# A change to a kernel

A Trainium2 kernel in raw Bass. Each change is traced through the code before it is run; then its result is given, and at the end why.

## The inputs

From the reference program:

~~~python
kernel_name = 'mk_early_fusion_d1_tok_img512_r4_da2184'
~~~

The reference program's inputs, by name, type and shape:

~~~text
x: float32 [16, 3, 224, 224]
txt: float32 [16, 128, 128]
L0_tok_W: float32 [128, 2352]
L0_tok_b: float32 [128]
L0_tok_class_token: float32 [1, 128]
L0_tok_pos_embed: float32 [65, 128]
L0_attn_Wqk: float32 [128, 256]
L0_attn_bqk: float32 [256]
L0_attn_lepe_w: float32 [128, 1, 3]
L0_attn_lepe_b: float32 [128]
L0_ffn_gate_w: float32 [8, 128]
L0_ffn_biases: float32 [8]
L0_ffn_w1: float32 [8, 128, 256]
L0_ffn_w3: float32 [8, 128, 256]
L0_ffn_w2: float32 [8, 256, 128]
L0_ffn_sw1: float32 [128, 256]
L0_ffn_sw3: float32 [128, 256]
L0_ffn_sw2: float32 [256, 128]
~~~

## The kernel

This version passes the check below. Parts that the changes do not touch are left out, as marked.

~~~python
import numpy as np
import concourse.bass as bass
from concourse import mybir
from contextlib import ExitStack
F32 = mybir.dt.float32
F32R = mybir.dt.float32r
BF16 = mybir.dt.bfloat16
I32 = mybir.dt.int32
U32 = mybir.dt.uint32
ALU = mybir.AluOpType
ACT = mybir.ActivationFunctionType
AX = mybir.AxisListType
P = 128
B, CH, IMG, GRID = 16, 3, 224, 8
PATCH = IMG // GRID
IN_D = CH * PATCH * PATCH
KB = IN_D // P
KR = IN_D - KB * P
D = 128
NP_, NT = GRID * GRID, 128
SEQ = 1 + NP_ + NT
NTOK = B * SEQ
H, HD = 8, 16
G = B // 2
LN_EPS, Z_EPS = 1e-5, 1e-6
E, HID = 8, 256
J = 3 * G + 1
CLS = J - 1
# ... lines 29 to 36 stand in the diff
FIRST_AT = {a: i for i, (a, _) in enumerate(FIRST)}
assert TILES % U == 0 and U % SLOTS == 0 and CAP >= NTOK + P and CAP % 256 == 0
# ... lines 39 to 43 left out
C_BASE = C_RANK + E
C_ONES = C_BASE + E
# ... lines 46 to 53 stand in the diff
    c[:, C_ID:C_ID + P] = np.eye(P)
    c[:, C_TRI:C_TRI + P] = np.triu(np.ones((P, P)), 1)
# ... lines 56 to 60 left out
    for half, at in enumerate((1 + np.arange(P) // 2, 1 + NP_ + np.arange(P))):
# ... lines 62 to 68 left out
    c[1::2, C_HALF + 1] = 1.0
    c[:, C_HALF + 2] = 1.0
# ... lines 71 to 88 stand in the diff
            return ctx.enter_context(nc.sbuf_tensor(name, shape, dt))
        def pb(name):
            return ctx.enter_context(nc.psum_tensor(name, [P, 512], F32))
        def sem(name):
            return ctx.enter_context(nc.semaphore(name))
        def sems(name, n):
# ... lines 95 to 101 stand in the diff
        gate_sb = cols[:, 4:4 + E]
        posb = sb("posb", [P, D])
# ... lines 104 to 112 left out
        ones_b = sb("ones_b", [P, P], BF16)
# ... lines 114 to 123 left out
        hrow = sb("hrow", [P, J, D])
# ... lines 125 to 144 left out
        x2T = sb("x2T", [P, J * P])
        xcls = sb("xcls", [B, D])
        xclsT = sb("xclsT", [P, B])
        ex_c, ft_c = sb("ex_c", [B, 2 * D]), sb("ft_c", [B, 2 * D])
# ... lines 149 to 155 stand in the diff
        ix8 = sb("ix8", [P, J, 8], U32)
        pick = sb("pick", [P, J, 2, E])
# ... lines 158 to 173 stand in the diff
        tf = sb("tf", [P, E])
        te = sb("te", [P, E])
# ... lines 176 to 181 stand in the diff
        xd = sb("xd", [P, J, 2, ROW])
        sh_s = [sb(f"sh_s{m}", [P, 3 * P]) for m in range(2)]
        sh_h = [sb(f"sh_h{m}", [P, 3 * P]) for m in range(2)]
        xs_all = sb("xs_all", [P, U, ROW])
        xs = [xs_all[:, u] for u in range(U)]
        pad = xs_all[:, 0]
# ... lines 188 to 192 left out
        hs, hm = ([att[:, i, u, :] for u in range(2)] for i in range(2))
# ... lines 194 to 203 stand in the diff
        x_loaded, txt_loaded = sems("x_loaded", 2), sems("txt_loaded", 3)
        ones_set, turns_set, pad_set, ids_ready = sem("ones_set"), sem("turns_set"), sem("pad_set"), sem("ids_ready")
        chain = sem("chain")
        small_set, bq_done = sem("small_set"), sem("bq_done")
# ... lines 208 to 223 left out
        den_done, num_done, zl_done, zr_done, ot_done = (
            sem(n) for n in ("den_done", "num_done", "zl_done", "zr_done", "ot_done"))
        lc_done, tap_done, hl_done, s_done = sem("lc_done"), sem("tap_done"), sem("hl_done"), sem("s_done")
        sr_done, h2_done = sem("sr_done"), sem("h2_done")
        bs2, st2_done, lv2_done, rs2_done, nm2_done, x2_done = (
# ... lines 229 to 238 stand in the diff
        xs_loaded = sems("xs_loaded", U)
        tx_done, xsT_done, up_done, silu_done, hm_done, th_done, hmT_done, dn_done, ys_done = (
# ... lines 241 to 248 stand in the diff
                eng.wait_ge(s, value)
        def tiles_of(g):
            return list(range(3 * g, 3 * g + 3)) + ([CLS] if g == G - 1 else [])
        def rows_of(j):
            return B if j == CLS else P
# ... lines 254 to 259 left out
        def up_banks(c, m):
            return [(5, 7), (2, 1), (4, 0)][(2 * c + m + (2 if c > EARLY else 0)) % 3]
        SH = G + 1
# ... lines 263 to 271 stand in the diff
            return (u - back) % SLOTS
# ... lines 273 to 280 left out
        def out_views(c):
            a, b = CHUNKS[c]
            if a == CLS:
                return [(out.rearrange("(b s) d -> b s d", s=SEQ)[:, 0, :], hrow[0:B, CLS, :])]
            g0, g1 = a // 3, b // 3
            o = out.rearrange("(g b s) d -> s b g d", b=2, s=SEQ)
            h = hrow[:, a:b, :].rearrange("p (g t) d -> p t g d", t=3)
            views = [(o[1 + NP_:SEQ, i, g0:g1, :], h[:, 1 + i]) for i in range(2)]
            return views + [(o[1:1 + NP_, :, g, :], hrow[:, 3 * g, :]) for g in range(g0, g1)]
        @block.sync
        def _(sp):
# ... lines 292 to 301 left out
            for g in range(1, G):
# ... lines 303 to 306 left out
                if g == 1:
                    texts = txt[4:B].rearrange("(g b) t d -> t g b d", b=2)
                    rows = hrow[:, 6:CLS, :].rearrange("p (g t) d -> p g t d", t=3)
# ... lines 310 to 318 left out
            def loaded_values(name, ap, n, low, high):
# ... lines 320 to 364 stand in the diff
            act.dma_start(cls_in[:, 0, :], cls[:, :].broadcast_to([B, D])).then_inc(s_cls, 16)
            act.dma_start(cls_in[:, 1, :], pos[0:1, :].broadcast_to([B, D])).then_inc(s_cls, 16)
            act.dma_start(cst[:], consts[:, :]).then_inc(s_cst, 16)
# ... lines 368 to 385 left out
            def columns1(g):
                act.wait_ge(xt_turned, g + 1)
                after(act, hl_done, g - 1)
                nc.scalar.copy(xT[g % 2][:, 2:2 * SEQ], bank[2][:, 0:2 * (SEQ - 1)]).then_inc(xT_done, 1)
            def scores(g):
# ... lines 391 to 396 stand in the diff
                A(ex[:, 0:2, :], bank[0][:].rearrange("p (t c) -> p t c", t=2), ACT.Exp, bias=-1.0).then_inc(exa_done, 1)
            def exps_rest(g):
                act.wait_ge(qkb_done, g + 1)
                A(ex[:, 2, :], bank[1][:, 0:2 * D], ACT.Exp, bias=-1.0).then_inc(exb_done, 1)
# ... lines 401 to 471 left out
            def round_w13(e):
                part = slice(e * 2 * HID, (e + 1) * 2 * HID)
                nc.scalar.copy(w13_h[:, part], w13_flat[:, part]).then_inc(wh_done, 1)
            for i in range(-1, G - 1):
                if i == 0:
                    act.wait_ge(cls_pe, C_QKT)
                    for k in range(2):
                        nc.scalar.copy(qq[:, k, 0, :], bank[6][:, 32:34]).then_inc(cls_act, 1)
                    nc.scalar.copy(kc[:], bank[6][:, 64:65]).then_inc(cls_act, 1)
                if i >= 1:
                    inverse(i - 1)
# ... lines 483 to 490 stand in the diff
                    if i < 2:
# ... lines 492 to 506 left out
                if i >= 0:
# ... lines 508 to 513 stand in the diff
                    inverse_log(i)
            def shared_silu(c, m):
                n = shared_cols(c)[1]
                act.wait_ge(sh_up, 2 * c + m + 1)
                after(act, sh_mul, 2 * c - 1 + m)
                A(sh_s[m][:, 0:n], bank[up_banks(c, m)[0]][:, 0:n], ACT.Silu).then_inc(sh_act, 1)
            act.wait_ge(s_wexp, 96)
# ... lines 521 to 527 stand in the diff
            by_turns(G - 1)
            round_w13(2)
# ... lines 530 to 540 left out
            nc.scalar.copy(s_col[:].rearrange("p (g b) -> p g b", b=2), s_all[:, :, 0:2]).then_inc(s_done, 1)
# ... lines 542 to 547 stand in the diff
                last = A(lv2[0:rows, at], mv2[0:rows, at, 1], ACT.Ln, bias=LN_EPS)
# ... lines 549 to 557 left out
            round_w13(4)
            act.wait_ge(nm2_done, G)
# ... lines 560 to 577 stand in the diff
            shared_silu(4, 1)
            shared_silu(5, 0)
# ... lines 580 to 588 stand in the diff
                after(act, hm_done[slot(u, 2)], turns(n, u, 2))
                A(hs[q][:], bank[2 + q][:, 0:HID], ACT.Silu).then_inc(silu_done[at], 1)
            def turned(n, u):
                at, q = slot(u, 1), (u - 1) % 2
                act.wait_ge(th_done[at], turns(n, u, 1))
                after(act, dn_done[slot(u, 3)], turns(n, u, 3))
                nc.scalar.copy(hmT[q][:], bank[4 + q][:, 0:HID].rearrange("p (m t) -> p m t", m=2)).then_inc(hmT_done[at], 1)
# ... lines 596 to 603 stand in the diff
                if exists(n, u, 1):
                    turned(n, u)
# ... lines 606 to 635 stand in the diff
                    src = cst[:, at + HD * min(t, 1):at + HD * min(t, 1) + HD]
                    nc.gpsimd.tensor_copy(table[:, t, :].rearrange("p (h d) -> p h d", d=HD),
                                          src.rearrange("p (h d) -> p h d", h=1).broadcast_to([P, 2 * H, HD])
# ... lines 639 to 649 stand in the diff
                if g == G - 1:
                    pool.wait_ge(twice_done, len(tiles_of(g)))
                for j in tiles_of(g):
                    rows = rows_of(j)
                    for k in range(2):
# ... lines 655 to 670 stand in the diff
            steps = [0]
            def then(ins):
                steps[0] += 1
                ins.then_inc(chain, 1)
                dve.wait_ge(chain, steps[0])
# ... lines 676 to 756 left out
            def second_rows(g):
                dve.wait_ge(sr_done, g + 1)
                at = slice(3 * g, 3 * g + 3)
                V.tensor_tensor(hrow[:, at, :], bank[3][:, 0:3 * D].rearrange("p (t d) -> p t d", t=3), hrow[:, at, :],
                                ALU.add).then_inc(h2_done, 1)
# ... lines 762 to 770 stand in the diff
                dve.wait_ge(sc_done, g + 1)
                then(V.tensor_tensor(scb[:, a:b, :], sc[:, a:b, :],
# ... lines 773 to 780 stand in the diff
                then(last)
                then(V.tensor_tensor(pick[:, a:b], cst[:, C_CHOICE:C_CHOICE + E].rearrange("p (o k e) -> p o k e", o=1, k=1)
# ... lines 783 to 789 left out
                first = 0 if g > 0 else 1
# ... lines 791 to 793 left out
            def positions(g):
# ... lines 795 to 797 left out
                V.tensor_tensor(prod[:, a:b], pick[:, a:b],
# ... lines 799 to 809 stand in the diff
            V.memset(sc[:], 0.0).then_inc(small_set, 1)
            V.memset(ones_b[:], 1.0).then_inc(small_set, 1)
# ... lines 812 to 847 left out
            for i in range(G - 1):
# ... lines 849 to 864 left out
                elu_rest(i)
# ... lines 866 to 871 stand in the diff
                if i == 1:
# ... lines 873 to 883 left out
            def shared_mul(c, m):
                n = shared_cols(c)[1]
                dve.wait_ge(sh_act, 2 * c + m + 1)
                if m == 0 and c != EARLY:
                    after(dve, sh_down, c - 1 if c == EARLY + 1 else c)
                V.tensor_tensor(hidden_of(c, m)[:, 0:n], sh_s[m][:, 0:n], bank[up_banks(c, m)[1]][:, 0:n], ALU.mult
                                ).then_inc(sh_mul, 1)
            def shared_add(c):
                dve.wait_ge(sh_down, c + 1)
                if c < G:
                    V.tensor_tensor(hrow[:, 3 * c:3 * c + 3, :], bank[3][:, 0:3 * D].rearrange("p (t d) -> p t d", t=3),
                                    hrow[:, 3 * c:3 * c + 3, :], ALU.add).then_inc(sh_add, 1)
                else:
                    V.tensor_tensor(hrow[0:B, CLS, :], bank[3][0:B, 0:D], hrow[0:B, CLS, :], ALU.add).then_inc(sh_add, 1)
            def remainder_w13(e):
                dve.wait_ge(wh_done, e + 1)
                part = slice(e * 2 * HID, (e + 1) * 2 * HID)
# ... lines 901 to 914 left out
            heads(G - 1)
# ... lines 916 to 921 stand in the diff
            mixed(G - 1)
# ... lines 923 to 936 left out
            for rows, at in ((P, slice(3 * (G - 1), CLS)), (B, slice(CLS, J))):
# ... lines 938 to 943 stand in the diff
                rows = rows_of(j)
# ... lines 945 to 949 left out
            shared_mul(2, 1)
# ... lines 951 to 956 stand in the diff
            shared_mul(3, 0)
# ... lines 958 to 960 left out
            then(V.tensor_scalar(ti[:, 1, :], ti[:, 0, :], 7, None, ALU.arith_shift_right))
# ... lines 962 to 976 stand in the diff
            tile_no, tile_row = cst[:, C_TILE:C_TILE + 1], cst[:, C_TILE + 1:C_TILE + 2]
# ... lines 978 to 984 stand in the diff
            shared_add(4)
            shared_mul(5, 0)
            dve.wait_ge(cols_turned, 1)
            V.tensor_copy(tab[:], bank[6][0:1, 0:2 * TILES].rearrange("p (k t) -> p k t", k=2)).then_inc(tab_done, 1)
            shared_mul(5, 1)
# ... lines 990 to 1016 stand in the diff
                after(dve, up_done[slot(u, 2)], turns(n, u, 2))
                V.tensor_copy(xsT_h[q][:], bank[q][:, 0:P]).then_inc(xh_done, 1)
                dve.wait_ge(xh_done, U * n + u + 1)
                V.tensor_tensor(xsT_l[q][:], bank[q][:, 0:P], xsT_h[q][:], ALU.subtract
# ... lines 1021 to 1027 stand in the diff
                V.tensor_tensor(hm[q][:], hs[q][:], bank[2 + q][:, HID:2 * HID], ALU.mult).then_inc(hm_done[at], 1)
            def dve_step(n, u):
                if exists(n, u, 0):
# ... lines 1031 to 1084 stand in the diff
            def tokens(g, part):
                p = g % 2
                first, end = ((0, 5), (5, 10), (10, 15), (15, KB + 1))[part]
# ... lines 1088 to 1169 left out
            def turn_second(g):
                pe.wait_ge(x2_done, g + 2 if g == G - 1 else g + 1)
                after(pe, pr_done, g)
                for t, j in enumerate(tiles_of(g)):
                    rows = rows_of(j)
                    last = T(bank[6][:, P * t:P * t + rows], xd[0:rows, j, 0, 0:D], ident[0:rows, 0:rows])
                last.then_inc(x2_turned, 1)
            def gate(g):
                pe.wait_ge(x2T_done, g + 1)
                for t, j in enumerate(tiles_of(g)):
                    rows = rows_of(j)
# ... lines 1181 to 1183 left out
            def place(g):
# ... lines 1185 to 1191 left out
                for t in range(n - 1):
# ... lines 1193 to 1199 stand in the diff
            T(bank[6][:, 0:B], xcls[:], ident[0:B, 0:B]).then_inc(cls_pe, 1)
# ... lines 1201 to 1375 left out
            for k in range(SLOTS):
                pe.wait_ge(ys_done[k], TILES // SLOTS)
            shared_down(EARLY)
            shared_up(EARLY + 1, 1)
            shared_up(EARLY + 2, 0)
# ... lines 1381 to 1387 stand in the diff
    import concourse.bacc as bacc
# ... lines 1389 to 1408 left out
    arrays = {f"in_{k}": np.asarray(v) for k, v in arrays.items()}
# ... lines 1410 to 1416 stand in the diff
~~~

## The check

Each version is built for the chip and then run in the instruction-level simulator with its race detector on. The run must end, and the outputs must be finite and agree with the reference within bounds. A version can fail by a data race, a semaphore race, a deadlock, NaN or inf, wrong values, a read of memory that it has not written, or a refusal by the build. The simulator fills memory that was never written with NaN and refuses most reads of bytes that still belong to an earlier tile. The race detector takes semaphore waits and drains, with what follows from them, as order. Queue order serves between TensorE's matmuls and transposes, except in the row-tile case below; on another engine it does not order a compute instruction's write after an earlier compute instruction's read, whatever the distance. It also counts as data races, when nothing orders them, two engines on one PSUM bank and 32-partition quadrant, reads included; two matmuls from different row tiles of one tiling mode into one bank and quadrant; and two Pool instructions in which different Q7 cores both read or both write the same 16 partitions, the cores being counted from each operand's start partition. A wait on an engine's compute instruction covers its earlier compute instructions. Most reads of SBUF or PSUM bytes last written under another tensor's name are refused, padding included.

## Change 1, to the kernel above

~~~diff
--- before.py
+++ after.py
@@ -29,8 +29,12 @@
 NID = J * P
 CAP = 3328
 TILES = (2 * NTOK - E) // P + E
-ROW = D + 1
-BIG = 1 << 20
+ROW = D + 2
+LATE = 18
+PADS = 4
+UNUSED = TILES - -(-2 * NTOK // P)
+ACC = NTOK + PADS * P
+NROWS = ACC + (CLS - LATE) * P + B
 U = 8
 SLOTS = 2
 FIRST = [(0, 4), (4, 9), (9, 14), (14, KB)]
@@ -46,8 +50,7 @@
 C_HALF = C_ONES + E
 C_SPLIT = C_HALF + 6
 C_VALID = C_SPLIT + 4
-C_BUF = C_VALID + 1
-C_TILE = C_BUF + U
+C_TILE = C_VALID + 1
 NCONST = C_TILE + 2
 def constants():
     c = np.zeros((P, NCONST), np.float32)
@@ -71,18 +74,26 @@
     c[:, C_HALF + 5] = 1.0
     c[0:4, C_SPLIT:C_SPLIT + 4] = np.eye(4)
     c[0:B, C_VALID] = 1.0
-    c[:, C_BUF:C_BUF + U] = U - 1 - np.arange(U)
     c[:, C_TILE] = np.arange(P)
     c[:, C_TILE + 1] = P * np.arange(P)
     return c
 def destinations():
-    flat = np.arange(J)[None, :, None] * P + np.arange(P)[:, None, None]
-    ids = flat + np.arange(2)[None, None, :] * NID
-    return np.concatenate([ids.reshape(P, 2 * J), np.full((P, 1), BIG)], 1).astype(np.int32)
+    q, b = np.arange(P), np.arange(P) % 2
+    ids = np.zeros((P, J + PADS), np.int64)
+    for g in range(G):
+        ids[:, 3 * g] = (2 * g + b) * SEQ + 1 + q // 2
+        for i in range(2):
+            ids[:, 3 * g + 1 + i] = (2 * g + i) * SEQ + 1 + NP_ + q
+    for j in range(LATE, J):
+        ids[:, j] = ACC + (j - LATE) * P + q
+    ids[B:, CLS] = NTOK + q[B:]
+    for i in range(PADS):
+        ids[:, J + i] = NTOK + i * P + q
+    return ids.astype(np.int32)
 def build(nc, patches, txt, w_tok, cls, pos, wqk, bqk, small, gate_b,
           w1, w3, w2, sw1, sw3, sw2, consts, dests, out):
-    xs_dram = nc.dram_tensor("xs_dram", [E * CAP + P, ROW], F32).ap()
-    y_dram = nc.dram_tensor("y_dram", [2 * NID, D], F32).ap()
+    xs_dram = nc.dram_tensor("xs_dram", [E * CAP + UNUSED * P, ROW], F32).ap()
+    out_rows, out = out, out[0:NTOK, :]
     ctx = ExitStack()
     with ctx:
         def sb(name, shape, dt=F32):
@@ -95,7 +106,7 @@
             return [sem(f"{name}{i}") for i in range(n)]
         cst = sb("cst", [P, NCONST])
         ident, mask = cst[:, C_ID:C_ID + P], cst[:, C_MASK:C_MASK + P]
-        dest_sb = sb("dest_sb", [P, 2 * J + 1], I32)
+        dest_sb = sb("dest_sb", [P, J + PADS], I32)
         wt = sb("wt", [P, KB, D])
         wt_rest = sb("wt_rest", [KR + 1, D])
         cols = sb("cols", [P, 4 + E])
@@ -149,7 +160,7 @@
         kc = sb("kc", [P, 1])
         kv_c = sb("kv_c", [P, D])
         bank = [pb(f"bank{i}") for i in range(8)]
-        GATE_AT, PLACE_AT, TOTAL_AT = 400, 440, 480
+        GATE_AT, PLACE_AT, TOTAL_AT, CUT_AT = 400, 440, 480, 488
         sc = sb("sc", [P, J, E])
         scb = sb("scb", [P, J, E])
         mx8 = sb("mx8", [P, J, 8])
@@ -158,16 +169,12 @@
         bc = [sb(f"bc{g}", [P, 5 if g == G - 1 else 4, E], BF16) for g in range(G)]
         total = sb("total", [P, E], BF16)
         prod = sb("prod", [P, J, 2, E])
-        pos_2 = sb("pos_2", [P, J, 2])
         pos_i = sb("pos_i", [P, J, 2], I32)
-        swap, keep = sb("swap", [P, J]), sb("keep", [P, J])
-        part = sb("part", [P, 2, 2, J])
-        by_slot = sb("by_slot", [P, 2, J])
-        t_n = sb("t_n", [P, 2, U])
-        tab_n = sb("tab_n", [P, 2, U], I32)
+        cuts = sb("cuts", [P, 4, E])
+        worst = sb("worst", [P, 1])
+        flag = sb("flag", [P, 1], I32)
         mx = sb("mx", [P, J])
-        sg = sb("sg", [P, 2, J])
-        weight = sb("weight", [P, 2, J])
+        sg = [sb(f"sg{i}", [P, J, E]) for i in range(3)]
         t_w = sb("t_w", [P, E])
         raw8 = sb("raw8", [P, J, 8])
         ti = sb("ti", [P, 2, E], I32)
@@ -176,6 +183,7 @@
         gone = sb("gone", [P, 2, E])
         gone_sum = sb("gone_sum", [P, 2])
         tab_cols = sb("tab_cols", [P, 2])
+        full = sb("full", [P, E])
         tab = sb("tab", [1, 2, TILES], I32)
         tab_r, tab_e = tab[:, 0, :], tab[:, 1, :]
         tab_p = sb("tab_p", [P, E], I32)
@@ -194,10 +202,9 @@
         hmT = [att[:, 2, u, :].rearrange("p (m t) -> p m t", m=2) for u in range(2)]
         ys = [att[:, 3:5].rearrange("p a t c -> p (a t c)")[:, D * u:D * u + D] for u in range(U)]
         goal = [sb(f"goal{u}", [P, ROW - D]) for u in range(U)]
-        y_rows = xd[:].rearrange("p j k r -> p (j k r)")[:, 0:2 * J * D].rearrange("p (k j d) -> p k j d", k=2, d=D)
+        acc = xd[:].rearrange("p j k r -> p (j k r)")[:, 0:(J - LATE) * D].rearrange("p (j d) -> p j d", d=D)
         YC = 6
         CHUNKS = [(a, min(a + YC, J)) for a in range(0, J, YC)]
-        FINISHED = (0, 1, 2, 4, 3)
         first_loaded = sems("first_loaded", len(FIRST))
         s_cst, s_wtok, s_cls, s_pos, s_wqk, s_bq, s_cols, s_ids, s_wexp = (
             sem(n) for n in ("s_cst", "s_wtok", "s_cls", "s_pos", "s_wqk", "s_bq", "s_cols", "s_ids", "s_wexp"))
@@ -229,10 +236,10 @@
             sem(n) for n in ("bs2", "st2_done", "lv2_done", "rs2_done", "nm2_done", "x2_done"))
         x2_turned, x2T_done, gate_done, sc_done = (sem(n) for n in ("x2_turned", "x2T_done", "gate_done", "sc_done"))
         both_done, place_done, pr_done, pos_done = (sem(n) for n in ("both_done", "place_done", "pr_done", "pos_done"))
-        raw_done, twice_done = sem("raw_done"), sem("twice_done")
+        twice_done, flag_done, paced = sem("twice_done"), sem("flag_done"), sem("paced")
         scattered, padded, tab_done, ends_done = sem("scattered"), sem("padded"), sem("tab_done"), sem("ends_done")
         cols_done, cols_turned = sem("cols_done"), sem("cols_turned")
-        top_done, sg_done, weight_done, slots_done = sem("top_done"), sem("sg_done"), sem("weight_done"), sem("slots_done")
+        ea_done, la_done, sg_done = sem("ea_done"), sem("la_done"), sem("sg_done")
         sh_up, sh_act, sh_mul, sh_down, sh_add = (
             sem(n) for n in ("sh_up", "sh_act", "sh_mul", "sh_down", "sh_add"))
         wh_done, wl_done, xh_done = sem("wh_done"), sem("wl_done"), sem("xh_done")
@@ -241,8 +248,8 @@
             sems(n, SLOTS) for n in ("tx_done", "xsT_done", "up_done", "silu_done", "hm_done", "th_done",
                                      "hmT_done", "dn_done", "ys_done"))
         y_sent = sems("y_sent", U)
-        y_loaded = [sems(f"y_loaded{k}_", len(CHUNKS)) for k in range(2)]
-        scaled, fin_first, fin_done, out_sent = sem("scaled"), sem("fin_first"), sem("fin_done"), sem("out_sent")
+        acc_loaded = sems("acc_loaded", 3)
+        fin_done, out_sent, end_sent = sem("fin_done"), sem("out_sent"), sem("end_sent")
         block = ctx.enter_context(nc.Block())
         def after(eng, s, value):
             if not isinstance(value, int) or value > 0:
@@ -263,9 +270,6 @@
         EARLY = 6
         def hidden_of(c, m):
             return xrow[m][:].rearrange("p t d -> p (t d)") if c == EARLY else sh_h[m]
-        def weighed_by_act(c):
-            a, b = CHUNKS[c]
-            return a if a == CLS else (a + b) // 2 if b == CLS else b
         def shared_cols(c):
             return (384 * c, 384) if c < G else (CLS * P, B)
         def slot(u, back):
@@ -320,45 +324,43 @@
                 regs = [sp.alloc_register(f"{name}{i}") for i in range(n)]
                 sp.reg_load(regs, ap)
                 return [sp.snap(r, donate=True, min_val=low, max_val=high) for r in regs]
+            def store_whole(c, first, step):
+                sp.wait_ge(sh_add, 2 * c + 2)
+                for dst, src in out_views(c)[first::step]:
+                    sp.dma_start(dst, src).then_inc(out_sent, 16)
             sp.wait_ge(pad_set, 2)
-            sp.dma_start(xs_dram[E * CAP:, :], pad).then_inc(padded, 16)
+            for i in range(UNUSED):
+                sp.dma_start(xs_dram[E * CAP + P * i:E * CAP + P * i + P, :], xs[1 + i % (PADS - 1)]).then_inc(padded, 16)
+            store_whole(0, 0, 1)
             sp.wait_ge(ends_done, 1)
             for row in loaded_values("end", tab_p[0:1, :], E, 0, E * CAP - P):
                 sp.dma_start(xs_dram[bass.ds(row, P), :], pad).then_inc(padded, 16)
+            store_whole(1, 0, 1)
             sp.wait_ge(tab_done, 1)
-            rows = loaded_values("first_row", tab_r[0:1, 0:U], U, 0, E * CAP)
-            sp.wait_ge(padded, 16 * (E + 1))
+            rows = loaded_values("first_row", tab_r[0:1, 0:U], U, 0, E * CAP + (UNUSED - 1) * P)
+            sp.wait_ge(padded, 16 * (E + UNUSED))
             sp.wait_ge(scattered, 16 * 2 * J)
             for u in range(U):
                 sp.dma_start(xs[u], xs_dram[bass.ds(rows[u], P), :]).then_inc(xs_loaded[u], 16)
-            sp.wait_ge(tab_done, 2)
-            def tiles_needed(k):
-                return [sp.value_load(tab_n[0:1, k, u:u + 1], min_val=16, max_val=16 * (TILES // U)) for u in range(U)]
-            needed = [tiles_needed(0)]
+            store_whole(2, 0, 2)
             row_regs = [sp.alloc_register(f"row{u}") for u in range(U)]
             for n in range(1, TILES // U):
-                if n == 2:
-                    needed.append(tiles_needed(1))
                 sp.reg_load(row_regs, tab_r[0:1, U * n:U * n + U])
                 for u in range(U):
-                    row = sp.snap(row_regs[u], min_val=0, max_val=E * CAP)
+                    row = sp.snap(row_regs[u], min_val=0, max_val=E * CAP + (UNUSED - 1) * P)
                     sp.wait_ge(hm_done[u % SLOTS], (U // SLOTS) * (n - 1) + u // SLOTS + 1)
                     sp.dma_start(xs[u], xs_dram[bass.ds(row, P), :]).then_inc(xs_loaded[u], 16)
-            for k in range(2):
-                for u in range(U):
-                    sp.wait_ge(y_sent[u], needed[k][u])
-                for c, (a, b) in enumerate(CHUNKS):
-                    rows = rows_of(a)
-                    sp.dma_start(y_rows[0:rows, k, a:b, :],
-                                 y_dram[k * NID + a * P:k * NID + a * P + rows * (b - a), :].rearrange(
-                                     "(j q) d -> q j d", q=rows)).then_inc(y_loaded[k][c], 16)
-            for turn, c in enumerate(FINISHED):
-                sp.wait_ge(fin_done, turn + 1)
-                for dst, src in out_views(c)[0::(1 if c < 2 else 2)]:
-                    sp.dma_start(dst, src).then_inc(out_sent, 16)
             for u in range(U):
-                sp.wait_ge(y_sent[u], 16 * (TILES // U))
-            sp.wait_ge(out_sent, 16 * sum(len(out_views(c)) for c in range(len(CHUNKS))))
+                sp.wait_ge(y_sent[u], 16 * (1 + TILES // U))
+            for i in range(2):
+                sp.dma_start(acc[:, 3 * i:3 * i + 3, :], out_rows[ACC + 3 * P * i:ACC + 3 * P * i + 3 * P, :].rearrange(
+                    "(j q) d -> q j d", q=P)).then_inc(acc_loaded[i], 16)
+            sp.dma_start(acc[0:B, CLS - LATE, :], out_rows[NROWS - B:NROWS, :]).then_inc(acc_loaded[2], 16)
+            sp.wait_ge(fin_done, 2)
+            for dst, src in out_views(3)[0::2]:
+                sp.dma_start(dst, src).then_inc(end_sent, 16)
+            sp.wait_ge(out_sent, 16 * sum(len(out_views(c)) for c in range(3)))
+            sp.wait_ge(end_sent, 16 * sum(len(out_views(c)) for c in range(3, len(CHUNKS))))
         @block.scalar
         def _(act):
             A = nc.scalar.activation
@@ -391,6 +393,15 @@
                 act.wait_ge(gate_done, g + 1)
                 nc.scalar.copy(sc[:, 3 * g:3 * g + 3, :], bank[6][:, GATE_AT:GATE_AT + 3 * E].rearrange(
                     "p (j e) -> p j e", e=E)).then_inc(sc_done, 1)
+            def sigmoids(g, step):
+                a, b = 3 * g, (J if g == G - 1 else 3 * g + 3)
+                act.wait_ge((sc_done, ea_done, la_done)[step], g + 1)
+                if step == 0:
+                    A(sg[0][:, a:b, :], sc[:, a:b, :], ACT.Exp, scale=-1.0).then_inc(ea_done, 1)
+                if step == 1:
+                    A(sg[1][:, a:b, :], sg[0][:, a:b, :], ACT.Ln, bias=1.0).then_inc(la_done, 1)
+                if step == 2:
+                    A(sg[2][:, a:b, :], sg[1][:, a:b, :], ACT.Exp, scale=-1.0).then_inc(sg_done, 1)
             def exps_most(g):
                 act.wait_ge(qka_done, g + 1)
                 after(act, ftb_done, g)
@@ -483,8 +494,12 @@
                 if i >= 0:
                     exps_most(i)
                     by_turns(i)
+                    if i >= 2:
+                        sigmoids(i - 2, 1)
                     exps_rest(i)
                     centre_tap(i)
+                    if i >= 2:
+                        sigmoids(i - 2, 2)
                 if i >= 1:
                     rstd2(i - 1)
                 if i + 1 < G:
@@ -508,6 +523,8 @@
                     turned_queries(i)
                 if i + 1 < G:
                     columns1(i + 1)
+                if i >= 1:
+                    sigmoids(i - 1, 0)
                 if i == G - 2:
                     centre_tap(G - 1)
                 if i >= 0:
@@ -521,7 +538,9 @@
             act.wait_ge(tok_done, G)
             inverse(G - 2)
             exps_most(G - 1)
+            sigmoids(G - 3, 1)
             exps_rest(G - 1)
+            sigmoids(G - 3, 2)
             round_w13(0)
             round_w13(1)
             queries(G - 1)
@@ -542,6 +561,8 @@
             shared_silu(0, 1)
             round_w13(3)
             act.preload_act_table_set("natural_log_exp_and_others")
+            for step in range(3):
+                sigmoids(G - 2, step)
             act.wait_ge(st2_done, G + 1)
             last_tiles = [(P, slice(3 * (G - 1), CLS)), (B, slice(CLS, J))]
             for rows, at in last_tiles:
@@ -560,18 +581,22 @@
             A(xd[:, CLS - 1, 0, 0:D], hrow[:, CLS - 1, :], ACT.Identity, bias=nm2[:, CLS - 1:CLS],
               scale=rs2[:, CLS - 1:CLS]).then_inc(x2_done, 1)
             shared_silu(2, 1)
-            act.wait_ge(x2_turned, G)
-            nc.scalar.copy(x2T[:, 3 * P * (G - 1):3 * P * (G - 1) + 3 * P + B], bank[6][:, 0:3 * P + B]).then_inc(x2T_done, 1)
-            round_w13(5)
-            act.wait_ge(gate_done, G)
-            nc.scalar.copy(sc[:, 3 * (G - 1):CLS, :], bank[6][:, GATE_AT:GATE_AT + 3 * E].rearrange("p (j e) -> p j e", e=E))
-            nc.scalar.copy(sc[0:B, CLS, :], bank[6][0:B, GATE_AT + 3 * E:GATE_AT + 4 * E]).then_inc(sc_done, 1)
             act.wait_ge(x2_done, G + 1)
             for j in tiles_of(G - 1):
                 rows = rows_of(j)
                 nc.scalar.copy(xd[0:rows, j, 1, 0:D], xd[0:rows, j, 0, 0:D]).then_inc(twice_done, 1)
+            act.wait_ge(x2_turned, G)
+            nc.scalar.copy(x2T[:, 3 * P * (G - 1):3 * P * (G - 1) + 3 * P + B], bank[6][:, 0:3 * P + B]).then_inc(x2T_done, 1)
+            act.preload_act_table_set("natural_log_exp_and_others")
+            act.wait_ge(gate_done, G)
+            nc.scalar.copy(sc[:, 3 * (G - 1):CLS, :], bank[6][:, GATE_AT:GATE_AT + 3 * E].rearrange("p (j e) -> p j e", e=E))
+            nc.scalar.copy(sc[0:B, CLS, :], bank[6][0:B, GATE_AT + 3 * E:GATE_AT + 4 * E]).then_inc(sc_done, 1)
+            for step in range(3):
+                sigmoids(G - 1, step)
+            act.preload_act_table(ACT.Silu)
+            round_w13(5)
+            shared_silu(3, 0)
             round_w13(6)
-            shared_silu(3, 0)
             shared_silu(3, 1)
             round_w13(7)
             shared_silu(4, 0)
@@ -580,9 +605,9 @@
             shared_silu(5, 1)
             shared_silu(EARLY, 0)
             shared_silu(EARLY, 1)
-            act.wait_ge(top_done, 1)
-            A(sg[:], by_slot[:], ACT.Exp, scale=-1.0).then_inc(sg_done, 1)
-            act.preload_act_table(ACT.Silu)
+            act.wait_ge(sh_add, EARLY)
+            for dst, src in out_views(2)[1::2]:
+                act.dma_start(dst, src).then_inc(out_sent, 16)
             def gate(n, u):
                 at, q = slot(u, 0), u % 2
                 act.wait_ge(up_done[at], turns(n, u, 0))
@@ -596,8 +621,10 @@
             def result(n, u):
                 at, q, buf = slot(u, 2), u % 2, (u - 2) % U
                 act.wait_ge(dn_done[at], turns(n, u, 2))
-                after(act, y_sent[buf], 16 * (n - 1 if u < 2 else n))
-                nc.scalar.copy(ys[buf][:], bank[6 + q][:, 0:D]).then_inc(ys_done[at], 1)
+                use = n - 1 if u < 2 else n
+                if use > 0:
+                    act.wait_ge(y_sent[buf], 16 * (1 + use))
+                A(ys[buf][:], bank[6 + q][:, 0:D], ACT.Copy, scale=goal[buf][:, 1:2]).then_inc(ys_done[at], 1)
             def act_step(n, u):
                 if exists(n, u, 0):
                     gate(n, u)
@@ -606,30 +633,18 @@
                 if exists(n, u, 2):
                     result(n, u)
             expert_steps(act, act_step, 2)
-            def second_results(c):
-                a = CHUNKS[c][0]
-                act.wait_ge(y_loaded[1][c], 16)
-                for j in range(a, weighed_by_act(c)):
-                    last = A(y_rows[:, 1, j, :], y_rows[:, 1, j, :], ACT.Copy, scale=weight[:, 1, j:j + 1])
-                last.then_inc(scaled, 1)
-            act.wait_ge(weight_done, 1)
-            shared_silu(EARLY + 1, 0)
-            shared_silu(EARLY + 1, 1)
-            second_results(0)
-            shared_silu(EARLY + 2, 0)
-            shared_silu(EARLY + 2, 1)
-            second_results(1)
-            for c in range(2, len(CHUNKS) - 1):
-                second_results(c)
-            for turn, c in list(enumerate(FINISHED))[2:]:
-                act.wait_ge(fin_done, turn + 1)
-                for dst, src in out_views(c)[1::2]:
-                    act.dma_start(dst, src).then_inc(out_sent, 16)
+            for c in range(EARLY + 1, SH):
+                for m in range(2):
+                    shared_silu(c, m)
+            for i, c in enumerate((4, 3)):
+                act.wait_ge(fin_done, i + 1)
+                for dst, src in out_views(c)[0 if c == 4 else 1::2]:
+                    act.dma_start(dst, src).then_inc(end_sent, 16)
         @block.gpsimd
         def _(pool):
             for i in range(2):
                 nc.gpsimd.memset(xr[i][:], 1.0).then_inc(ones_set, 1)
-            nc.gpsimd.memset(pad, 0.0).then_inc(pad_set, 1)
+            nc.gpsimd.memset(xs_all[:, 0:PADS], 0.0).then_inc(pad_set, 1)
             pool.wait_ge(s_cst, 16)
             for table, at in ((cosx, C_COS), (sinx, C_SIN)):
                 for t in range(3):
@@ -639,11 +654,20 @@
                                           ).then_inc(turns_set, 1)
             pool.wait_ge(s_ids, 16)
             pool.wait_ge(pad_set, 1)
-            nc.gpsimd.tensor_copy(pad[:, D:D + 1].bitcast(I32), dest_sb[:, 2 * J:2 * J + 1]).then_inc(pad_set, 1)
-            nc.gpsimd.tensor_copy(xd[:, :, :, D:D + 1].bitcast(I32),
-                                  dest_sb[:, 0:2 * J].rearrange("p (j k o) -> p j k o", k=2, o=1)
-                                  ).then_inc(ids_ready, 1)
-            pool.wait_ge(ids_ready, 1)
+            nc.gpsimd.tensor_copy(xs_all[:, 0:PADS, D:D + 1].bitcast(I32),
+                                  dest_sb[:, J:J + PADS].rearrange("p (j o) -> p j o", o=1)).then_inc(pad_set, 1)
+            for k in range(2):
+                nc.gpsimd.tensor_copy(xd[:, :, k, D:D + 1].bitcast(I32),
+                                      dest_sb[:, 0:J].rearrange("p (j o) -> p j o", o=1)).then_inc(ids_ready, 1)
+            for u in range(U):
+                a, b = (NROWS - NTOK) // P * u // (U - 1), (NROWS - NTOK) // P * (u + 1) // (U - 1)
+                if u < U - 1:
+                    rows = out_rows[NTOK + P * a:NTOK + P * b, :].rearrange("(j q) d -> q j d", q=P)
+                    blank = pad[:, 0:D].rearrange("p (j d) -> p j d", j=1).broadcast_to([P, b - a, D])
+                else:
+                    rows, blank = out_rows[NROWS - B:NROWS, :], pad[0:B, 0:D]
+                pool.dma_start(rows, blank).then_inc(y_sent[u], 16)
+            pool.wait_ge(ids_ready, 2)
             for g in range(G):
                 pool.wait_ge(pos_done, g + 1)
                 pool.wait_ge(x2_done, g + 2 if g == G - 1 else g + 1)
@@ -655,16 +679,27 @@
                         nc.gpsimd.indirect_dma_start(
                             out=xs_dram[:, :], out_offset=bass.IndirectOffsetOnAxis(ap=pos_i[0:rows, j, k:k + 1], axis=0),
                             in_=xd[0:rows, j, k, :], in_offset=None).then_inc(scattered, 16)
-            bound_reg = pool.alloc_register("bound")
-            pool.reg_mov(bound_reg, 2 * NID - 1)
-            bound = pool.snap(bound_reg)
+            flag_reg, turn_reg, lag = (pool.alloc_register(n) for n in ("flag", "turn", "lag"))
+            pool.wait_ge(flag_done, 1)
+            pool.reg_load(flag_reg, flag[0:1, 0:1])
+            pool.wait_ge(out_sent, 16 * sum(len(out_views(c)) for c in range(3)))
+            for u in range(U):
+                pool.wait_ge(y_sent[u], 16)
             for t in range(TILES):
                 u = t % U
+                if t > 0:
+                    if t % U == 1:
+                        pool.reg_alu(turn_reg, flag_reg, 16 * (1 + t // U), ALU.add)
+                        pool.reg_alu(lag, turn_reg, 16, ALU.max)
+                    pool.wait_ge(y_sent[(t - 1) % U], lag)
+                    pool.sem_inc(paced, 1)
+                if t >= 3:
+                    pool.wait_ge(y_sent[(t - 3) % U], 16 * (2 + (t - 3) // U))
                 pool.wait_ge(ys_done[t % SLOTS], t // SLOTS + 1)
                 nc.gpsimd.indirect_dma_start(
-                    out=y_dram[:, :],
+                    out=out_rows[:, :],
                     out_offset=bass.IndirectOffsetOnAxis(ap=goal[u][:, 0:1].bitcast(I32), axis=0),
-                    in_=ys[u][:], in_offset=None, bounds_check=bound, oob_is_err=False).then_inc(y_sent[u], 16)
+                    in_=ys[u][:], in_offset=None, compute_op=ALU.add).then_inc(y_sent[u], 16)
         @block.vector
         def _(dve):
             V = nc.vector
@@ -762,9 +797,6 @@
             def second_stats(g):
                 dve.wait_ge(h2_done, g + 1)
                 tile_stats(st2, mv2, [3 * g, 3 * g + 1, 3 * g + 2], bs2, seen2).then_inc(st2_done, 1)
-            def raw_best(g):
-                for j in tiles_of(g):
-                    V.max(raw8[:, j, :], sc[:, j, :]).then_inc(raw_done, 1)
             def choices(g):
                 tiles = tiles_of(g)
                 a, b, n = 3 * g, (J if g == G - 1 else 3 * g + 3), len(tiles)
@@ -773,8 +805,6 @@
                                      gateb_sb[:].rearrange("p (o e) -> p o e", o=1).broadcast_to([P, n, E]), ALU.add))
                 for j in tiles:
                     last = V.max(mx8[:, j, :], scb[:, j, :])
-                if g < G - 1:
-                    raw_best(g)
                 then(last)
                 for j in tiles:
                     last = V.max_index(ix8[:, j, :], mx8[:, j, :], scb[:, j, :])
@@ -799,11 +829,18 @@
                                 bank[6][:, PLACE_AT:PLACE_AT + n * E].rearrange("p (j k e) -> p j k e", k=1, e=E)
                                 .broadcast_to([P, n, 2, E]), ALU.mult).then_inc(pr_done, 1)
                 dve.wait_ge(pr_done, g + 1)
-                V.tensor_reduce(pos_2[:, a:b, :], prod[:, a:b], AX.X, ALU.add).then_inc(slots_done, 1)
-                dve.wait_ge(slots_done, g + 1)
                 with nc.allow_low_precision(reason="whole numbers below 2 ** 24"):
-                    V.tensor_reduce(pos_i[:, a:b, 0], pos_2[:, a:b, :], AX.X, ALU.min)
-                    V.tensor_reduce(pos_i[:, a:b, 1], pos_2[:, a:b, :], AX.X, ALU.max).then_inc(pos_done, 1)
+                    V.tensor_reduce(pos_i[:, a:b, :], prod[:, a:b], AX.X, ALU.add).then_inc(pos_done, 1)
+            def weights(g):
+                a, b = 3 * g, (J if g == G - 1 else 3 * g + 3)
+                dve.wait_ge(sg_done, g + 1)
+                for j in tiles_of(g):
+                    last = V.max(raw8[:, j, :], sg[2][:, j, :])
+                then(last)
+                then(V.tensor_tensor(mx[:, a:b], raw8[:, a:b, 0], raw8[:, a:b, 1], ALU.add))
+                then(V.reciprocal(mx[:, a:b], mx[:, a:b]))
+                V.tensor_tensor(xd[:, a:b, :, D + 1], raw8[:, a:b, 0:2],
+                                mx[:, a:b].rearrange("p (j k) -> p j k", k=1).broadcast_to([P, b - a, 2]), ALU.mult)
             dve.wait_ge(s_cls, 32)
             then(V.tensor_tensor(hrow[0:B, CLS, :], cls_in[:, 0, :], cls_in[:, 1, :], ALU.mult))
             tile_stats(st1, mv1, [CLS], bs1, seen1).then_inc(cls_dve, 1)
@@ -866,6 +903,7 @@
                 if i == 0:
                     mean_texts(2, 1, 2)
                 if i >= 2:
+                    weights(i - 2)
                     positions(i - 2)
                 if i >= 1:
                     mean2(i - 1)
@@ -916,6 +954,7 @@
             mean2(G - 2)
             tap_behind(G - 1)
             remainder_w13(0)
+            weights(G - 3)
             positions(G - 3)
             remainder_w13(1)
             attended(G - 1)
@@ -938,6 +977,7 @@
                 last = less_mean(nm2, mv2, rs2, rows, at)
             last.then_inc(nm2_done, 1)
             shared_mul(1, 1)
+            weights(G - 2)
             positions(G - 2)
             dve.wait_ge(nm2_done, G)
             for j in (CLS - 3, CLS - 2, CLS):
@@ -951,6 +991,7 @@
             remainder_w13(4)
             shared_add(1)
             choices(G - 1)
+            weights(G - 1)
             positions(G - 1)
             V.tensor_tensor(tab_p[:], bank[6][:, TOTAL_AT:TOTAL_AT + E], cst[:, C_BASE:C_BASE + E], ALU.add).then_inc(ends_done, 1)
             shared_add(2)
@@ -962,15 +1003,6 @@
             then(V.tensor_copy(tf[:], ti[:, 1, :]))
             shared_mul(4, 0)
             shared_add(3)
-            raw_best(G - 1)
-            then(V.tensor_tensor(swap[:], ix8[:, :, 0], ix8[:, :, 1], ALU.is_gt))
-            dve.wait_ge(raw_done, J)
-            then(V.tensor_scalar(keep[:], swap[:], -1.0, 1.0, ALU.mult, ALU.add))
-            best = raw8[:, :, 0:2].rearrange("p j k -> p k j")
-            V.tensor_tensor(part[:, 0], best, keep[:].rearrange("p (k j) -> p k j", k=1).broadcast_to([P, 2, J]), ALU.mult)
-            then(V.tensor_tensor(part[:, 1], best[:, ::-1, :], swap[:].rearrange("p (k j) -> p k j", k=1)
-                                 .broadcast_to([P, 2, J]), ALU.mult))
-            V.tensor_tensor(by_slot[:], part[:, 0], part[:, 1], ALU.add).then_inc(top_done, 1)
             shared_mul(4, 1)
             V.tensor_scalar(t_w[:], tf[:], float(-P), float(CAP), ALU.mult, ALU.add)
             then(V.tensor_tensor_scan(te[:], cst[:, C_ONES:C_ONES + E], tf[:], 0.0, ALU.mult, ALU.add))
@@ -978,7 +1010,7 @@
             V.tensor_scalar(gone[:, 1, :], te[:], tile_no, None, ALU.is_le)
             then(V.scalar_tensor_tensor(out=gone[:, 0, :], in0=te[:], scalar=tile_no, in1=t_w[:], op0=ALU.is_le, op1=ALU.mult))
             then(V.tensor_reduce(gone_sum[:], gone[:], AX.X, ALU.add))
-            V.tensor_scalar(tab_cols[:, 0:1], gone_sum[:, 0:1], tile_row, float(E * CAP), ALU.add, ALU.min)
+            V.tensor_scalar(tab_cols[:, 0:1], gone_sum[:, 0:1], tile_row, float(E * CAP + (UNUSED - 1) * P), ALU.add, ALU.min)
             V.tensor_scalar(tab_cols[:, 1:2], gone_sum[:, 1:2], float(E - 1), float(2 * D), ALU.min, ALU.mult
                             ).then_inc(cols_done, 1)
             remainder_w13(6)
@@ -990,27 +1022,18 @@
             remainder_w13(7)
             shared_mul(EARLY, 0)
             shared_mul(EARLY, 1)
+            shared_add(5)
+            V.tensor_scalar(full[:], tf[:], float(P), None, ALU.mult)
+            cut = bank[6][:, CUT_AT:CUT_AT + 2 * E].rearrange("p (k e) -> p k e", k=2)
             for k in range(2):
-                last = V.tensor_scalar(t_n[:, k, :], cst[:, C_BUF:C_BUF + U], te[:, E - 2 + k:E - 1 + k], None, ALU.add)
+                last = V.tensor_scalar(cuts[:, 2 + k, :], cut[:, k, :], float(P * (k - 2)), None, ALU.add)
             then(last)
-            then(V.tensor_copy(tab_n[:], t_n[:]))
-            then(V.tensor_scalar(tab_n[:], tab_n[:], 3, None, ALU.arith_shift_right))
-            V.tensor_scalar(tab_n[:], tab_n[:], 4, None, ALU.logical_shift_left).then_inc(tab_done, 1)
-            shared_add(5)
-            def weights(step):
-                if step == 2:
-                    dve.wait_ge(sg_done, 1)
-                    then(V.tensor_scalar(sg[:], sg[:], 1.0, None, ALU.add))
-                if step == 3:
-                    then(V.reciprocal(sg[:], sg[:]))
-                if step == 4:
-                    then(V.tensor_tensor(mx[:], sg[:, 0, :], sg[:, 1, :], ALU.add))
-                if step == 5:
-                    then(V.reciprocal(mx[:], mx[:]))
-                if step == 6:
-                    for k in range(2):
-                        last = V.tensor_tensor(weight[:, k, :], sg[:, k, :], mx[:], ALU.mult)
-                    last.then_inc(weight_done, 1)
+            for k in range(2):
+                last = V.scalar_tensor_tensor(out=cuts[:, k, :], in0=full[:], scalar=float(-P * (k + 1)), in1=cut[:, k, :],
+                                              op0=ALU.add, op1=ALU.subtract)
+            then(last)
+            then(V.tensor_reduce(worst[:], cuts[:].rearrange("p k e -> p (k e)"), AX.X, ALU.min))
+            V.tensor_scalar(flag[:], worst[:], 0.0, 16.0, ALU.is_lt, ALU.mult).then_inc(flag_done, 1)
             def untransposed(n, u):
                 q = u % 2
                 dve.wait_ge(tx_done[slot(u, 0)], turns(n, u, 0))
@@ -1021,7 +1044,9 @@
                                 ).then_inc(xsT_done[slot(u, 0)], 1)
             def gated(n, u):
                 at, q, buf = slot(u, 2), u % 2, (u - 2) % U
-                after(dve, y_sent[buf], 16 * (n - 1 if u < 2 else n))
+                use = n - 1 if u < 2 else n
+                if use > 0:
+                    dve.wait_ge(y_sent[buf], 16 * (1 + use))
                 V.tensor_copy(goal[buf][:], xs[buf][:, D:ROW])
                 dve.wait_ge(silu_done[at], turns(n, u, 2))
                 after(dve, th_done[slot(u, 4)], turns(n, u, 4))
@@ -1031,54 +1056,22 @@
                     untransposed(n, u)
                 if exists(n, u, 2):
                     gated(n, u)
-                if n == 0:
-                    weights(u)
             expert_steps(dve, dve_step, 2)
-            def first_results(c):
-                a, b = CHUNKS[c]
-                rows = rows_of(a)
-                dve.wait_ge(y_loaded[0][c], 16)
-                for j in range(a, b):
-                    last = V.scalar_tensor_tensor(
-                        out=hrow[0:rows, j, :], in0=y_rows[0:rows, 0, j, :], scalar=weight[0:rows, 0, j:j + 1],
-                        in1=hrow[0:rows, j, :], op0=ALU.mult, op1=ALU.add)
-                last.then_inc(fin_first, 1)
-            def all_results(c):
-                a, b = CHUNKS[c]
-                m = weighed_by_act(c)
-                rows = rows_of(a)
-                dve.wait_ge(fin_first, c + 1)
-                dve.wait_ge(y_loaded[1][c], 16)
-                for j in range(m, b):
-                    last = V.scalar_tensor_tensor(
-                        out=hrow[0:rows, j, :], in0=y_rows[0:rows, 1, j, :], scalar=weight[0:rows, 1, j:j + 1],
-                        in1=hrow[0:rows, j, :], op0=ALU.mult, op1=ALU.add)
-                if m > a:
-                    dve.wait_ge(scaled, c + 1)
-                    last = V.tensor_tensor(hrow[:, a:m, :], hrow[:, a:m, :], y_rows[:, 1, a:m, :], ALU.add)
-                last.then_inc(fin_done, 1)
-            dve.wait_ge(weight_done, 1)
-            dve.wait_ge(sh_add, EARLY)
-            first_results(0)
-            first_results(1)
             shared_add(EARLY)
-            shared_mul(EARLY + 1, 0)
-            first_results(2)
-            shared_mul(EARLY + 1, 1)
-            dve.wait_ge(sh_add, EARLY + 1)
-            first_results(3)
-            all_results(0)
-            shared_mul(EARLY + 2, 0)
-            shared_mul(EARLY + 2, 1)
-            dve.wait_ge(fin_first, 4)
-            shared_add(EARLY + 1)
-            all_results(1)
-            shared_add(EARLY + 2)
-            dve.wait_ge(sh_add, EARLY + 3)
-            first_results(4)
-            all_results(2)
-            all_results(4)
-            all_results(3)
+            for c in range(EARLY + 1, SH):
+                for m in range(2):
+                    shared_mul(c, m)
+                if c == G - 1:
+                    shared_add(c)
+            shared_add(G)
+            dve.wait_ge(sh_add, SH)
+            dve.wait_ge(acc_loaded[2], 16)
+            V.tensor_tensor(hrow[0:B, CLS, :], hrow[0:B, CLS, :], acc[0:B, CLS - LATE, :], ALU.add).then_inc(fin_done, 1)
+            for i in range(2):
+                at = slice(LATE + 3 * i, LATE + 3 * i + 3)
+                dve.wait_ge(acc_loaded[i], 16)
+                last = V.tensor_tensor(hrow[:, at, :], hrow[:, at, :], acc[:, 3 * i:3 * i + 3, :], ALU.add)
+            last.then_inc(fin_done, 1)
         @block.tensor
         def _(pe):
             M, T = nc.tensor.matmul, nc.tensor.transpose
@@ -1193,7 +1186,9 @@
                     last = M(bank[6][:, PLACE_AT + (t + 1) * E:PLACE_AT + n * E], ones_b[:],
                              bc[g][:, 1 + t:2 + t, :].broadcast_to([P, n - 1 - t, E]), start=False, stop=(t == n - 2))
                 if g == G - 1:
-                    last = M(bank[6][:, TOTAL_AT:TOTAL_AT + E], ones_b[:], total[:], start=True, stop=True)
+                    M(bank[6][:, TOTAL_AT:TOTAL_AT + E], ones_b[:], total[:], start=True, stop=True)
+                    for k, cut in enumerate((5, 3)):
+                        last = M(bank[6][:, CUT_AT + E * k:CUT_AT + E * k + E], ones_b[:], bc[cut][:, 0, :], start=True, stop=True)
                 last.then_inc(place_done, 1)
             pe.wait_ge(s_cst, 16)
             pe.wait_ge(cls_act, C_ROW)
@@ -1381,7 +1376,6 @@
             shared_up(EARLY + 2, 1)
             shared_down(EARLY + 1)
             shared_down(EARLY + 2)
-_OUT = (NTOK, D)
 def kernel(x, txt, L0_tok_W, L0_tok_b, L0_tok_class_token, L0_tok_pos_embed, L0_attn_Wqk, L0_attn_bqk,
            L0_attn_lepe_w, L0_attn_lepe_b, L0_ffn_gate_w, L0_ffn_biases, L0_ffn_w1, L0_ffn_w3, L0_ffn_w2,
            L0_ffn_sw1, L0_ffn_sw3, L0_ffn_sw2):
@@ -1410,7 +1404,7 @@
     nc = bacc.Bacc("TRN2", target_bir_lowering=False, num_devices=1)
     args = [nc.dram_tensor(k, a.shape, mybir.dt.from_np(a.dtype), kind="ExternalInput").ap()
             for k, a in arrays.items()]
-    args.append(nc.dram_tensor("out_tokens", _OUT, F32, kind="ExternalOutput").ap())
+    args.append(nc.dram_tensor("out_tokens", (NROWS, D), F32, kind="ExternalOutput").ap())
     build(nc, *args)
     r = run_bass_kernel_spmd(nc, [arrays], core_ids=[0])
-    return np.asarray(r.results[0]["out_tokens"]).reshape(B, SEQ, D)
+    return np.asarray(r.results[0]["out_tokens"])[0:NTOK].reshape(B, SEQ, D)
~~~

### Trace

1. Hunks in order.
- Constants: `ROW = D + 2`, `LATE`, `PADS`, `UNUSED`, `ACC`, `NROWS`; `C_BUF` goes; `C_TILE` moves.
- `destinations()` returns output rows; `xs_dram` gets `UNUSED` blocks; `y_dram` goes; `out_rows` is the extended output.
- New buffers `cuts`, `worst`, `flag`, `sg[0..2]`, `full`, `acc` (a view of `xd`); new columns `CUT_AT` in bank 6.
- Semaphores `flag_done`, `paced`, `ea_done`, `la_done`, `acc_loaded`, `end_sent`.
- SP: stores of chunks 0 to 2 before the experts, then loads of `acc`.
- ACT: `sigmoids`, weighted `result`, moved copies and table loads.
- Pool: four pad tiles, blank DMAs on `y_sent`, paced accumulating scatters into `out_rows`.
- DVE: `weights`, `cuts`/`flag`, short final add. PE: two matmuls at `CUT_AT`.

2. Sizes. SEQ = 193, NTOK = 3088, J = 25, CLS = 24. TILES = 6168//128 + 8 = 56, UNUSED = 56 − 49 = 7. ACC = 3600, NROWS = 3600 + 768 + 16 = 4384. For a tile t past the real total, the sum of `t_w` plus `tile_row` gives E*CAP + P*(t − total). As total ≥ 49, the offset is at most 6 blocks, which matches `(UNUSED - 1) * P`. Blocks 0 to 6 are all written from `xs[1 + i % 3]`, with 16*(E + UNUSED) awaited. In bounds and written.

3. Destinations. Tiles 0 to 17 map to true token rows, matching `out_views`; 18 to 24 map to ACC + 128*(j − 18) + q. CLS scatters only 16 rows, ending at 3600 + 768 + 16 = 4384. Pads map to 3088 + 128i + q. Weight column D+1 of each pad is 0 from the memset of `xs_all[:, 0:PADS]`, so pads add zeros.

4. Who initialises the accumulation targets? Token rows come from `store_whole(0)`, `(1)`, `(2)`, with half of chunk 2 on ACT: 4 + 4 + 2 + 2 = 12 views, and Pool waits `out_sent` for 16*12. The ACC and pad rows come from the blank DMAs: (NROWS − NTOK)//P = 10, with cut points 0,1,2,4,5,7,8,10 for u = 0..6, then the last 16 rows at u = 7. Pool waits `y_sent[u]` ≥ 16 for all eight before the first scatter. Both are complete before any add.

5. Can two accumulates meet on one row? The Trainium skill's DMA page warns that an accumulate beside another access of the same bytes loses data unless a semaphore wait separates them. Tile t waits `y_sent[(t - 3) % U]` ≥ 16*(2 + (t−3)//U): t = 3 waits 32 on buffer 0, t = 11 waits 48 there. So only t, t−1 and t−2 overlap. With flag = 16, t = 1 sets lag = 32 and waits buffer 0 ≥ 32; t = 8 waits buffer 7 ≥ 32; t = 9 sets 48. Fully serial. With flag = 0 the lag at t = 1 is 16 and at t = 9 is 32, both already met.

6. Is flag = 0 safe? It needs full − 128 − cut5 ≥ 0, full − 256 − cut3 ≥ 0, cut5 ≥ 256 and cut3 ≥ 128 for every expert. A token before group 3 sits at least three tiles ahead of the next expert. One in groups 3 to 4 is at most at tile count − 2 and reappears at tile ≥ 1: distance 3. A later one reappears at tile ≥ 2: distance 3. Full ≥ 384, so pad-0 rows of neighbouring experts are also three tiles apart; unused tiles cycle pads 1, 2, 3. How `bc[g][:, 0]` is filled is in omitted lines; its use beside `total` fits a running count.

7. Bank 6. `CUT_AT` 488 to 503 fits in 512 and lies apart from TOTAL at 480 to 487. The later transpose for `cols_turned` writes columns 0 to 111 only, and DVE waits it. The next bank-6 writer on the printed lines is the expert down result for q = 0, which needs `hm` from DVE after its cut reads. No collision follows.

8. `goal` and `ys`. ACT reads `goal[buf][:, 1:2]` as scale. DVE's goal copy precedes its `hm_done` increment, which leads through th, hmT and dn to `dn_done`. Reuse waits `16 * (1 + use)`: for n = 1, u = 0, buffer 6, use is 0 and no wait is needed; for n = 1, u = 2, buffer 0, it waits 32, blank plus first scatter.

9. Weights. `sigmoids` wait `sc_done`, `ea_done`, `la_done` in turn, so ACT's read-after-writes are covered. DVE waits `sg_done`, and each dependent operation passes through `then`. The write to `xd[..., D + 1]` has no increment, but `positions(g)` follows on DVE and Pool waits `pos_done`. exp(−ln(1+exp(−s))) is the sigmoid; top two and normalisation match the old rank pairing.

10. Loop deadlock? `sigmoids(i - 1, 0)` covers g = 0..5, steps 1 and 2 cover 0..4 in the loop and 5 after, and G−2 and G−1 follow. Where `scores(g)` and `centre_tap`'s wait stand is partly omitted; no printed line closes a cycle. `store_whole(c)` waits `sh_add` 2, 4, 6: the first two precede DVE's `ends_done` and `tab_done`. The third waits for `shared_add(5)`, which DVE issues before its experts. Tail: mul(7), add(7), mul(8), add(8) agree with PE's up(8,1), down(7), down(8).

11. Does the first load overwrite the blank DMAs' source? The blanks read `pad`, which is `xs_all[:, 0]`; SP loads `xs[0]` into it. SP waits `padded` and `scattered`, not `y_sent`. The blanks precede the scatters on the same Pool queue. The skill's DMA page says that on one engine's queue a completed later descriptor implies the earlier one has finished reading, though not writing. Both shapes have 128 partitions (16 rows for the last blank and for the two scatters of CLS), hence 16 engines, and all scatters are awaited. On the chip the reads are finished. Whether the detector credits this is not settled by the code.

12. Final part. `acc` views `xd`, whose scatters were awaited. SP loads it after every `y_sent[u]` reaches 16*8 = 128. DVE adds after `sh_add` SH and `acc_loaded`. `end_sent` counts 2 on SP and 1 + 2 on ACT, equal to 4 + 1 views.

13. Weighing. Arithmetic, initialisation, pacing and counts hold. The riskiest new access is the first `xs[0]` load against the blank reads, held by the wait on `scattered` through queue read order alone; a data race is the likeliest failure if that is not credited. The forecast is a pass, with that reserve.

Verdict before the run: it passes the check (chance of passing: 62 in 100).

### Result

The version passed the check.

## Why change 1 passed

A near version failed with a data race:

~~~text
RaceCondition: Single-core race (core 0)
READ(out_tokens) without proper synchronization with prior op WRITE(out_tokens) that updates y_sent4 to 128, but this READ only waited on y_sent4 >= 112. Both are SDMA packets (numbered per (queue, engine) ring, over the whole run, in the order their producers registered them): prior is packet #110 on SWDGE queue 0 (qPoolDynamic) engine 3; current is packet #111 on SWDGE queue 0 (qPoolDynamic) engine 0: different SDMA engines of one queue, and nothing but a waited semaphore orders packets across engines. Remedy: wait the earlier DMA's semaphore before issuing the later one, or keep every packe [cut]
[cut]
~~~

From that version to this one (the hunks that bear on the fault; 4 others are left out):

~~~diff
--- before.py
+++ after.py
@@ -32,5 +32,7 @@
 ROW = D + 2
 LATE = 18
-ACC = NTOK + P
+PADS = 4
+UNUSED = TILES - -(-2 * NTOK // P)
+ACC = NTOK + PADS * P
 NROWS = ACC + (CLS - LATE) * P + B
 U = 8
@@ -86,9 +88,10 @@
         ids[:, j] = ACC + (j - LATE) * P + q
     ids[B:, CLS] = NTOK + q[B:]
-    ids[:, J] = NTOK + q
+    for i in range(PADS):
+        ids[:, J + i] = NTOK + i * P + q
     return ids.astype(np.int32)
 def build(nc, patches, txt, w_tok, cls, pos, wqk, bqk, small, gate_b,
           w1, w3, w2, sw1, sw3, sw2, consts, dests, out):
-    xs_dram = nc.dram_tensor("xs_dram", [E * CAP + P, ROW], F32).ap()
+    xs_dram = nc.dram_tensor("xs_dram", [E * CAP + UNUSED * P, ROW], F32).ap()
     out_rows, out = out, out[0:NTOK, :]
     ctx = ExitStack()
@@ -327,5 +330,6 @@
                     sp.dma_start(dst, src).then_inc(out_sent, 16)
             sp.wait_ge(pad_set, 2)
-            sp.dma_start(xs_dram[E * CAP:, :], pad).then_inc(padded, 16)
+            for i in range(UNUSED):
+                sp.dma_start(xs_dram[E * CAP + P * i:E * CAP + P * i + P, :], xs[1 + i % (PADS - 1)]).then_inc(padded, 16)
             store_whole(0, 0, 1)
             sp.wait_ge(ends_done, 1)
@@ -641,5 +645,5 @@
             for i in range(2):
                 nc.gpsimd.memset(xr[i][:], 1.0).then_inc(ones_set, 1)
-            nc.gpsimd.memset(pad, 0.0).then_inc(pad_set, 1)
+            nc.gpsimd.memset(xs_all[:, 0:PADS], 0.0).then_inc(pad_set, 1)
             pool.wait_ge(s_cst, 16)
             for table, at in ((cosx, C_COS), (sinx, C_SIN)):
@@ -651,12 +655,17 @@
             pool.wait_ge(s_ids, 16)
             pool.wait_ge(pad_set, 1)
-            nc.gpsimd.tensor_copy(pad[:, D:D + 1].bitcast(I32), dest_sb[:, J:J + 1]).then_inc(pad_set, 1)
+            nc.gpsimd.tensor_copy(xs_all[:, 0:PADS, D:D + 1].bitcast(I32),
+                                  dest_sb[:, J:J + PADS].rearrange("p (j o) -> p j o", o=1)).then_inc(pad_set, 1)
             for k in range(2):
                 nc.gpsimd.tensor_copy(xd[:, :, k, D:D + 1].bitcast(I32),
                                       dest_sb[:, 0:J].rearrange("p (j o) -> p j o", o=1)).then_inc(ids_ready, 1)
             for u in range(U):
-                first = NTOK + P * u
-                rows = min(P, NROWS - first)
-                pool.dma_start(out_rows[first:first + rows, :], pad[0:rows, 0:D]).then_inc(y_sent[u], 16)
+                a, b = (NROWS - NTOK) // P * u // (U - 1), (NROWS - NTOK) // P * (u + 1) // (U - 1)
+                if u < U - 1:
+                    rows = out_rows[NTOK + P * a:NTOK + P * b, :].rearrange("(j q) d -> q j d", q=P)
+                    blank = pad[:, 0:D].rearrange("p (j d) -> p j d", j=1).broadcast_to([P, b - a, D])
+                else:
+                    rows, blank = out_rows[NROWS - B:NROWS, :], pad[0:B, 0:D]
+                pool.dma_start(rows, blank).then_inc(y_sent[u], 16)
             pool.wait_ge(ids_ready, 2)
             for g in range(G):
@@ -1002,5 +1011,5 @@
             then(V.scalar_tensor_tensor(out=gone[:, 0, :], in0=te[:], scalar=tile_no, in1=t_w[:], op0=ALU.is_le, op1=ALU.mult))
             then(V.tensor_reduce(gone_sum[:], gone[:], AX.X, ALU.add))
-            V.tensor_scalar(tab_cols[:, 0:1], gone_sum[:, 0:1], tile_row, float(E * CAP), ALU.add, ALU.min)
+            V.tensor_scalar(tab_cols[:, 0:1], gone_sum[:, 0:1], tile_row, float(E * CAP + (UNUSED - 1) * P), ALU.add, ALU.min)
             V.tensor_scalar(tab_cols[:, 1:2], gone_sum[:, 1:2], float(E - 1), float(2 * D), ALU.min, ALU.mult
                             ).then_inc(cols_done, 1)
~~~

The place most likely to break is Pool's accumulating scatter. With flag 0, `pool.wait_ge(y_sent[(t - 3) % U], 16 * (2 + (t - 3) // U))` lets tiles t, t−1 and t−2 overlap, so any three consecutive tiles must name different output rows. The skill's DMA page gives the rule: an accumulate reads its destination and writes later, so an unwaited neighbour on the same bytes can lose an addition.

The near version had one pad block, `ids[:, J] = NTOK + q`, for partial tiles and all unused tiles. Its message fits: `y_sent4` reaches 128 with tile 52 (blank plus seven scatters), and with flag 0 tile 53 waits only 16*(1+6) = 112 there. At one packet per engine and DMA, 8 blanks and 50 row scatters make tiles 52 and 53 packets #110 and #111. Likely tile 52 is the last partial tile and 53 an unused one; the engines differ because padding starts part-way through a partial tile.

Now partial tiles keep pad 0, and `xs[1 + i % (PADS - 1)]` gives unused blocks pads 1, 2, 3 in turn. `float(E * CAP + (UNUSED - 1) * P)` lets each unused tile reach its own block. Pads repeat after three tiles, where the wait stands. Pad rows receive zeros and are not returned.

The trace in hindsight. Steps 5 and 6 decided it: at most three scatters overlap, and "unused tiles cycle pads 1, 2, 3". The recounts hold: 7 unused blocks, 12 early views, cut points up to 10, waits 32 and 48, 128 at the end, 5 end views. Step 6 rested on the left-out fill of `bc[g][:, 0]`, step 10 on left-out waits. Step 13 put the `xs[0]` load above the pads as riskiest; step 11 left open whether the checker credits queue read order there, and the pass shows that this load is accepted in this run. The skill's same-queue reading rule, with all 16 engines posting, supports it for the chip; that was not run. The serial path with flag 16 is settled by the code alone.

To carry over. When scatters become accumulating DMAs with several in flight, check that padding and unused tiles, not only real rows, name different destinations within the overlap window that the semaphore waits leave.
